# A change to a kernel

A Trainium2 kernel in raw Bass. Each change is traced through the code before it is run; then its result is given, and at the end why.

## The inputs

From the reference program:

~~~python
kernel_name = 'mk_adaln_ffn_d2_seqx_r4_a31d63'
~~~

The reference program's inputs, by name, type and shape:

~~~text
x: float32 [32, 64, 1024]
itok_B_0_15: int32 [32]
L0_cond_weights: float32 [16, 64, 64]
L0_ffn_w12: float32 [2048, 1024]
L0_ffn_b12: float32 [2048]
L0_ffn_w3: float32 [1024, 1024]
L0_ffn_b3: float32 [1024]
L1_cond_W: float32 [1024, 1024]
L1_cond_lora_A: float32 [16, 1024, 16]
L1_cond_lora_B: float32 [16, 16, 1024]
L1_ffn_W_org: float32 [1024, 1024]
L1_ffn_lora_down: float32 [8, 1024, 64]
L1_ffn_lora_up: float32 [8, 64, 1024]
L1_ffn_lora_keys: float32 [8, 128]
L1_ffn_Wq: float32 [128, 1024]
~~~

## The kernel

This version passes the check below. Parts that the changes do not touch are left out, as marked.

~~~python
from contextlib import ExitStack
import concourse.bass as bass
from concourse import mybir
from concourse.alu_op_type import AluOpType as ALU
F32 = mybir.dt.float32
F32R = mybir.dt.float32r
I32 = mybir.dt.int32
ACT = mybir.ActivationFunctionType
AX_X = mybir.AxisListType.X
P = 128
B, S, D = 32, 64, 1024
K = D // P
HALVES = 2
TOK = B * S // HALVES
TN = 512
TILES = TOK // TN
BT = TN // S
BH = TOK // S
PAIRS = BH // 2
RANK = 16
E, ER = 8, 64
KE = E * ER // P
NCOND = 16
COND = 0
UPGATE = COND + PAIRS
DOWN = UPGATE + 2 * K
LORA_A = DOWN + K
LINEAR = LORA_A + TILES
EXPERT_IN = LINEAR + K
FINAL = EXPERT_IN + KE
UNITS = FINAL + K + K // 2
USES = UNITS // 2
LOADS = USES - 1
BANK_USES = [22, 22, 21, 21, 2, 2]
FULLS = [22, 4, 21, 0, 1]
USE_UPGATE, USE_DOWN, USE_LINEAR, USE_EXPERT = 0, 8, 12, 16
USE_FINAL = [18, 18, 17, 17]
EXPERT_BANK = [0, 2, 4, 0]
EXPERT_USE = [16, 16, 1, 17]
EXPERT_FILL = [17, 17, 1, 18]
FINAL_FILL = [19, 1, 18]
KEY = 128
SCORE_SCALE = 1.0 / (S * KEY ** 0.5)
USE_XR = 0
def build(nc, x_pairs, x_t, idx, cond_w, w_upgate, b_upgate, w_down, b_down,
          w_linear, lora_a, lora_b, w_org, exp_in, exp_out, keys_t, wq_t, out_t):
    with ExitStack() as ctx:
        def sb(name, shape, dt=F32):
            return ctx.enter_context(nc.sbuf_tensor(name, shape, dt))
        def sem(name):
            return ctx.enter_context(nc.semaphore(name))
        even_hi, even_lo = sb("even_hi", [P, K, TOK], F32R), sb("even_lo", [P, K, TOK], F32R)
        odd_hi, odd_lo = sb("odd_hi", [P, K, TOK], F32R), sb("odd_lo", [P, K, TOK], F32R)
        inner = sb("inner", [P, 2, KE, TOK], F32R)
        g_hi, g_lo = inner[:, 0], inner[:, 1]
        xr = inner[:, :, 0]
        bs = inner[:, :, 1, 0:2 * TILES * P].rearrange("p h (s t m) -> p h s t m", s=2, t=TILES)
        w_hi, w_lo = sb("w_hi", [P, 2, K, P], F32R), sb("w_lo", [P, 2, K, P], F32R)
        w_raw = sb("w_raw", [P, 2, K * P])
        gathered = sb("gathered", [P, TILES, D])
        mix_hi, mix_lo = sb("mix_hi", [P, PAIRS, P], F32R), sb("mix_lo", [P, PAIRS, P], F32R)
        work = sb("work", [P, 4, TN])
        idx_sb = sb("idx_sb", [1, B], I32)
        b_up_sb = sb("b_up_sb", [P, 2 * K])
        b_dn_sb = sb("b_dn_sb", [P, K])
        keys_sb = sb("keys_sb", [P, E])
        mask = sb("mask", [P, BT])
        ident = sb("ident", [BH, BH])
        y_sum = sb("y_sum", [P, K, BH])
        q_sb = sb("q_sb", [P, BH])
        smax, sbias = sb("smax", [BH, 1]), sb("sbias", [BH, 1])
        ssum, sinv = sb("ssum", [BH, 1]), sb("sinv", [BH, 1])
        sexp = sb("sexp", [BH, E])
        coef_rows = sb("coef_rows", [BH, E, ER])
        coef = sb("coef", [P, KE, BH])
        banks = ctx.enter_context(nc.psum_tensor("banks", [P, 8, TN], F32))
        mixed = [banks[:, 4:6, :].rearrange("p a (c m) -> p (a c) m", m=P),
                 banks[:, 6:8, :].rearrange("p a (c m) -> p (a c) m", m=P)]
        router = banks[:, 7, :]
        small_loaded = sem("small_loaded")
        idx_loaded = sem("idx_loaded")
        mix_zeroed = sem("mix_zeroed")
        consts_made = sem("consts_made")
        raw_loaded = [sem(f"raw_loaded{s}") for s in range(2)]
        a_gathered = [sem(f"a_gathered{s}") for s in range(2)]
        w_hi_done = [sem(f"w_hi_done{s}") for s in range(2)]
        w_ready = [sem(f"w_ready{s}") for s in range(2)]
        unit_done = [sem(f"unit_done{s}") for s in range(2)]
        cond_gathered = sem("cond_gathered")
        mix_hi_done = sem("mix_hi_done")
        mix_ready = sem("mix_ready")
        b_gathered = sem("b_gathered")
        b_hi_done = sem("b_hi_done")
        b_split = sem("b_split")
        wq_loaded = sem("wq_loaded")
        mixed_hi_done = sem("mixed_hi_done")
        mixed_free = [sem(f"mixed_free{j}") for j in range(2)]
        bank_full = [sem(f"bank_full{b}") for b in range(5)]
        bank_free = [sem(f"bank_free{b}") for b in range(6)]
        gated_hi_done = [sem(f"gated_hi_done{t}") for t in range(TILES)]
        gated_ready = [sem(f"gated_ready{t}") for t in range(TILES)]
        xres_loaded = [sem(f"xres_loaded{t}") for t in range(TILES)]
        x1_hi_done = [sem(f"x1_hi_done{t}") for t in range(TILES)]
# ... lines 104 to 109 left out
        q_full = sem("q_full")
# ... lines 111 to 121 left out
        stored = [sem(f"stored{b}") for b in range(4)]
        passed = sem("passed")
        FIRST = 1
        def start_from_one(eng, semaphores):
            for semaphore in semaphores:
                eng.sem_inc(semaphore, FIRST)
        def wait_alone(eng, semaphore, count):
            eng.wait_ge(semaphore, count)
            eng.sem_inc(passed, 1)
        def use(h, u):
            return h * USES + u
        def load_count(h, pair, gather_seen):
            return h * LOADS + pair + 1 - gather_seen
        def tok(t):
            return slice(t * TN, (t + 1) * TN)
        def wait_group(eng, h, b, s, fills, pair):
            if b % 2 == 0:
                eng.wait_ge(bank_full[b], h * FULLS[b] + fills)
            else:
                eng.wait_ge(unit_done[s], FIRST + use(h, pair) + 1)
        def in_order(unit):
            return unit.rearrange("p k m -> p (k m)")
        def as_gathered(raw):
            return raw.rearrange("p (b k r) -> p b k r", k=K, r=RANK)
        def of_gather(unit):
            return unit.rearrange("p k (b r) -> p b k r", r=RANK)
        def chunk(buf, k, t):
            return buf[:, bass.ds(k, 1), tok(t)].rearrange("p a n -> p (a n)")
        def sync_engine(sp):
            sp.dma_start(idx_sb[:, :], idx).then_inc(idx_loaded, 16)
            sp.wait_ge(idx_loaded, 16)
            def load(h, pair, s, src, seen):
                sp.wait_ge(w_ready[s], FIRST + use(h, pair))
                sp.dma_start(w_raw[:, s, :], src).then_inc(raw_loaded[s], 16)
            def half(h):
                wait_alone(sp, q_full, FIRST + h)
                with sp.Fori(0, PAIRS) as pair:
                    for j in range(2):
                        v = sp.value_load(idx_sb[0:1, bass.ds(h * BH + pair * 2 + j, 1)],
                                          min_val=0, max_val=NCOND - 1)
                        sp.dma_start(gathered[j * S:(j + 1) * S, 0, bass.ds(pair * S, S)],
                                     cond_w[v]).then_inc(cond_gathered, 16)
                with sp.Fori(0, PAIRS // 2) as i:
                    for s in range(2):
                        load(h, COND // 2 + i, s, x_pairs[h * PAIRS + i * 2 + s], 0)
                wait_alone(sp, mix_ready, 2 * h + 2)
                wait_alone(sp, b_split, FIRST + h * K)
                for b in range(BH):
                    v = sp.value_load(idx_sb[0:1, bass.ds(h * BH + b, 1)], min_val=0, max_val=NCOND - 1)
                    r = (b % BT) * RANK
                    sp.dma_start(gathered[r:r + RANK, b // BT, :], lora_b[v]).then_inc(b_gathered, 16)
                with sp.Fori(0, K) as m:
                    for s in range(2):
                        load(h, UPGATE // 2 + m, s, w_upgate[m * 2 + s], 0)
                with sp.Fori(0, K // 2) as i:
                    for s in range(2):
                        load(h, DOWN // 2 + i, s, w_down[i * 2 + s], 0)
                for t in range(TILES):
                    wait_alone(sp, w_ready[t], FIRST + use(h, LORA_A // 2))
                    with sp.Fori(0, BT) as b:
                        v = sp.value_load(idx_sb[0:1, bass.ds(h * BH + t * BT + b, 1)],
                                          min_val=0, max_val=NCOND - 1)
                        sp.dma_start(w_raw[:, t, bass.ds(b * P, P)], lora_a[v]).then_inc(a_gathered[t], 16)
                with sp.Fori(0, K // 2) as i:
                    for s in range(2):
                        load(h, LINEAR // 2 + i, s, w_linear[i * 2 + s], 1)
                for s in range(2):
                    load(h, EXPERT_IN // 2, s, exp_in[s], 1)
                sp.wait_ge(b_split, FIRST + (h + 1) * K)
                sp.dma_start(gathered[:, 0, :], wq_t).then_inc(wq_loaded, 16)
                for s in range(2):
                    load(h, EXPERT_IN // 2 + 1, s, exp_in[2 + s], 1)
                with sp.Fori(0, 2) as q:
                    srcs = [w_org[q * 4], w_org[q * 4 + 1], exp_out[q * 2],
                            w_org[q * 4 + 2], w_org[q * 4 + 3], exp_out[q * 2 + 1]]
                    for j, src in enumerate(srcs):
                        load(h, FINAL // 2 + q * 3 + j // 2, j % 2, src, 1)
            with sp.Fori(0, HALVES) as h:
                half(h)
            load(HALVES, 0, 0, x_pairs[0], 0)
        def pool_engine(pool):
            start_from_one(pool, stored)
            for dst, src in ((b_up_sb, b_upgate), (b_dn_sb, b_down), (keys_sb, keys_t)):
                pool.dma_start(dst[:, :], src).then_inc(small_loaded, 16)
            pool.memset(mask[:, :], 1.0).then_inc(consts_made, 1)
            pool.memset(ident[:, :], 0.0).then_inc(consts_made, 1)
            pool.wait_ge(consts_made, 2)
            pool.affine_select(out=mask[:, :], in_=mask[:, :], compare_op=ALU.is_ge, fill=0.0, base=0,
                               pattern=[[-RANK, BT]], channel_multiplier=1).then_inc(consts_made, 1)
            pool.wait_ge(consts_made, 3)
            pool.affine_select(out=mask[:, :], in_=mask[:, :], compare_op=ALU.is_ge, fill=0.0, base=RANK - 1,
                               pattern=[[RANK, BT]], channel_multiplier=-1).then_inc(consts_made, 1)
            pool.affine_select(out=ident[:, :], in_=ident[:, :], compare_op=ALU.not_equal, fill=1.0, base=0,
                               pattern=[[-1, BH]], channel_multiplier=1).then_inc(consts_made, 1)
            def load_xres(h, n, t):
                pool.dma_start(work[:, t, :], x_t[n, :, bass.ds(h * TOK + t * TN, TN)]).then_inc(
                    xres_loaded[t], 16)
            def half(h):
                for t in range(TILES):
                    pool.wait_ge(bank_free[2 + t], FIRST + h * BANK_USES[2] + USE_DOWN)
                    load_xres(h, 0, t)
                with pool.Fori(0, K // 2 - 1) as i:
                    for j in range(2):
                        for t in range(TILES):
                            b = 2 * j + t
                            pool.wait_ge(bank_free[b], FIRST + h * BANK_USES[b] + USE_DOWN + i + 1)
                            load_xres(h, i * 2 + j + 1, t)
                for t in range(TILES):
                    pool.wait_ge(bank_free[t], FIRST + h * BANK_USES[t] + USE_DOWN + K // 2)
                    load_xres(h, K - 1, t)
                with pool.Fori(0, K // 2) as i:
                    for b in range(4):
                        pool.wait_ge(out_ready[b], h * (K // 2) + i + 1)
                        pool.dma_start(out_t[i * 2 + b // 2, :, bass.ds(h * TOK + (b % 2) * TN, TN)],
                                       work[:, b, :]).then_inc(out_stored[b], 16)
                    for b in range(4):
                        pool.wait_ge(out_stored[b], (h * (K // 2) + i + 1) * 16)
                        pool.sem_inc(stored[b], 1)
            with pool.Fori(0, HALVES) as h:
                half(h)
        def tensor_engine(pe):
            start_from_one(pe, unit_done + [q_full])
            def product(out, stat_hi, stat_lo, mov_hi, mov_lo, start, stop):
                pe.matmul(out, stat_hi, mov_hi, start=start, stop=False)
                pe.matmul(out, stat_hi, mov_lo, start=False, stop=False)
                return pe.matmul(out, stat_lo, mov_hi, start=False, stop=stop)
            def chunks(b, s, hi, lo, t, count=K, tile0=0, start=True, stop=True, last_wait=None):
                for k in range(count):
                    if k == count - 1 and last_wait is not None:
                        last_wait()
                    last = product(banks[:, b, :], w_hi[:, s, tile0 + k, :], w_lo[:, s, tile0 + k, :],
                                   hi[:, k, tok(t)], lo[:, k, tok(t)],
                                   start and k == 0, stop and k == count - 1)
                return last
            def half(h):
                wait_alone(pe, mix_ready, 2 * h + 2)
                with pe.Fori(0, PAIRS // 2) as i:
                    for j in range(2):
                        pe.wait_ge(w_ready[j], FIRST + use(h, COND // 2 + i) + 1)
                        pe.wait_ge(mixed_free[j], FIRST + h * (PAIRS // 2) + i)
                        mh = mix_hi[:, bass.ds(i * 2 + j, 1), :].rearrange("p a m -> p (a m)")
                        ml = mix_lo[:, bass.ds(i * 2 + j, 1), :].rearrange("p a m -> p (a m)")
                        for c in range(K):
                            last = product(mixed[j][:, c, :], w_hi[:, j, c, :], w_lo[:, j, c, :], mh, ml,
                                           True, True)
                        last.then_inc(unit_done[j], 1)
                for j in range(2):
                    wait_alone(pe, mixed_free[j], FIRST + (h + 1) * (PAIRS // 2))
                with pe.Fori(0, K) as m:
                    for s in range(2):
                        pe.wait_ge(w_ready[s], FIRST + use(h, UPGATE // 2 + m) + 1)
                        for t in range(TILES):
                            b = 2 * s + t
                            pe.wait_ge(bank_free[b], FIRST + h * BANK_USES[b] + USE_UPGATE + m)
                            chunks(b, s, even_hi, even_lo, t).then_inc(unit_done[s] if t else bank_full[b], 1)
                with pe.Fori(0, K // 2) as i:
                    for s in range(2):
                        pe.wait_ge(w_ready[s], FIRST + use(h, DOWN // 2 + i) + 1)
                        for t in range(TILES):
                            b = 2 * s + t
                            pe.wait_ge(bank_free[b], FIRST + h * BANK_USES[b] + USE_DOWN + i)
                            pe.wait_ge(gated_ready[t], h * K + K - 1)
                            chunks(b, s, odd_hi, odd_lo, t,
                                   last_wait=lambda: pe.wait_ge(gated_ready[t], h * K + K),
                                   ).then_inc(unit_done[s] if t else bank_full[b], 1)
                for t in range(TILES):
                    pe.wait_ge(w_ready[t], FIRST + use(h, LORA_A // 2) + 1)
                    pe.wait_ge(x1_ready[t], h * K + K - 1)
                    chunks(4 + t, t, even_hi, even_lo, t,
                           last_wait=lambda: pe.wait_ge(x1_ready[t], h * K + K),
                           ).then_inc(unit_done[t], 1)
                with pe.Fori(0, K // 2) as i:
                    for s in range(2):
                        pe.wait_ge(w_ready[s], FIRST + use(h, LINEAR // 2 + i) + 1)
                        for t in range(TILES):
                            b = 2 * s + t
                            pe.wait_ge(bank_free[b], FIRST + h * BANK_USES[b] + USE_LINEAR + i)
                            chunks(b, s, even_hi, even_lo, t, stop=False)
                            pe.wait_ge(xr_ready[t], h + 1)
                            product(banks[:, b, :], bs[:, 0, s, t], bs[:, 1, s, t], xr[:, 0, tok(t)],
                                    xr[:, 1, tok(t)], False, True).then_inc(unit_done[s] if t else bank_full[b], 1)
                for e in range(KE):
                    s = e % 2
                    pe.wait_ge(w_ready[s], FIRST + use(h, EXPERT_IN // 2 + e // 2) + 1)
                    for t in range(TILES):
                        b = EXPERT_BANK[e] + t
                        if e in (0, 1, 3):
                            pe.wait_ge(bank_free[b], FIRST + h * BANK_USES[b] + EXPERT_USE[e])
                        pe.wait_ge(bank_free[t], FIRST + h * BANK_USES[t] + USE_EXPERT)
                        chunks(b, s, odd_hi, odd_lo, t,
                               last_wait=lambda: pe.wait_ge(bank_free[2 + t], FIRST + h * BANK_USES[2] + USE_EXPERT),
                               ).then_inc(unit_done[s] if t else bank_full[b], 1)
                        if e == 1 and t == 0:
                            pe.wait_ge(q_copied, h + 1)
                            pe.wait_ge(small_loaded, 48)
                            pe.matmul(router[0:BH, 32:32 + E], q_sb[:, :], keys_sb[:, :],
                                      start=True, stop=True).then_inc(scores_full, 1)
                    if e == 0:
                        pe.wait_ge(wq_loaded, (h + 1) * 16)
                        for k in range(K):
                            last = pe.matmul(router[:, 0:BH], gathered[:, 0, k * P:(k + 1) * P],
                                             y_sum[:, k, :], start=(k == 0), stop=(k == K - 1))
                        last.then_inc(q_full, 1)
                    if e == 1:
                        pe.wait_ge(rows_done, h + 1)
                        pe.wait_ge(consts_made, 5)
                        for k in range(KE):
                            rows = coef_rows[:, 2 * k:2 * k + 2, :].rearrange("b e r -> b (e r)")
                            last = pe.matmul(router[:, 64 + k * BH:64 + (k + 1) * BH], rows, ident[:, :],
                                             start=True, stop=True)
                        last.then_inc(coef_full, 1)
                with pe.Fori(0, 2) as q:
                    for j in range(6):
                        s = j % 2
                        pe.wait_ge(w_ready[s], FIRST + use(h, FINAL // 2 + q * 3 + j // 2) + 1)
                        if j % 3 < 2:
                            for t in range(TILES):
                                b = 2 * (j % 3) + t
                                pe.wait_ge(bank_free[b], FIRST + h * BANK_USES[b] + USE_FINAL[b] + q * 2 + j // 3)
                                last = chunks(b, s, odd_hi, odd_lo, t, stop=False)
                            if t == TILES - 1:
                                last.then_inc(unit_done[s], 1)
                        else:
                            for b in range(4):
                                pe.wait_ge(g_ready[b % 2], (h + 1) * KE)
                                last = chunks(b, s, g_hi, g_lo, b % 2, count=KE, tile0=KE * (b // 2),
                                              start=False)
                                last.then_inc(unit_done[s] if b == 3 else bank_full[b], 1)
            with pe.Fori(0, HALVES) as h:
                half(h)
        def scalar_engine(act):
            def split(h, pair, s, seen=0, gather=False):
                if gather:
                    act.wait_ge(a_gathered[s], (h + 1) * BT * 16)
                else:
                    act.wait_ge(raw_loaded[s], load_count(h, pair, seen) * 16)
                act.wait_ge(unit_done[s], FIRST + use(h, pair))
                raw, hi = w_raw[:, s, :], w_hi[:, s, :, :]
                act.copy(of_gather(hi) if gather else in_order(hi), as_gathered(raw) if gather else raw
                         ).then_inc(w_hi_done[s], 1)
            def half(h):
                act.wait_ge(mix_zeroed, 1)
                act.wait_ge(cond_gathered, (h + 1) * BH * 16)
                for j in range(2):
                    r = slice(j * S, (j + 1) * S)
                    act.copy(mix_hi[r, :, r], gathered[r, 0, 0:PAIRS * S].rearrange("p (a d) -> p a d", a=PAIRS)
                             ).then_inc(mix_hi_done, 1)
                act.wait_ge(bank_free[3], FIRST + h * BANK_USES[3])
                with act.Fori(0, PAIRS // 2) as i:
                    for j in range(2):
                        split(h, COND // 2 + i + j, 1 - j)
                        act.wait_ge(unit_done[j], FIRST + use(h, COND // 2 + i) + 1)
                        act.copy(even_hi[:, :, bass.ds((i * 2 + j) * P, P)], mixed[j]).then_inc(mixed_hi_done, 1)
                act.wait_ge(small_loaded, 48)
                for t in range(TILES):
                    act.wait_ge(stored[t], FIRST + h * (K // 2))
                with act.Fori(0, K) as m:
                    split(h, UPGATE // 2 + m, 1)
                    for t in range(TILES):
                        wait_group(act, h, t, 0, USE_UPGATE + m + 1, UPGATE // 2 + m)
                        act.sem_inc(passed, 1)
                        act.activation(work[:, t, :], banks[:, t, :], ACT.Silu,
                                       bias=b_up_sb[:, bass.ds(m, 1)]).then_inc(bank_free[t], 1)
                    split(h, UPGATE // 2 + m + 1, 0)
                    for t in range(TILES):
                        act.wait_ge(bank_free[2 + t], FIRST + h * BANK_USES[2] + USE_UPGATE + m + 1)
                        act.copy(chunk(odd_hi, m, t),
                                 work[:, 2 + t, :]).then_inc(gated_hi_done[t], 1)
                def down(i, last):
                    for s in range(2):
                        if s == 0:
                            split(h, DOWN // 2 + i, 1)
                        else:
                            split(h, DOWN // 2 + i + 1, 0, gather=last)
                        for t in range(TILES):
                            b = 2 * s + t
                            act.wait_ge(bank_free[b], FIRST + h * BANK_USES[b] + USE_DOWN + i + 1)
                            act.copy(chunk(even_hi, i * 2 + s, t),
                                     work[:, 2 + t, :]).then_inc(x1_hi_done[t], 1)
                with act.Fori(0, K // 2 - 1) as i:
                    down(i, False)
                down(K // 2 - 1, True)
                def split_linear(pair, s, n):
                    act.wait_ge(unit_done[s], FIRST + use(h, pair))
                    act.copy(bs[:, 0, s], gathered[:, :, bass.ds(n * P, P)]).then_inc(b_hi_done, 1)
                    split(h, pair, s, seen=1)
                act.wait_ge(b_gathered, (h + 1) * BH * 16)
                split(h, LORA_A // 2, 1, gather=True)
                for t in range(TILES):
                    if t == 1:
                        split_linear(LINEAR // 2, 0, 0)
                    act.wait_ge(bank_free[4 + t], FIRST + h * BANK_USES[4] + USE_XR + 1)
                    act.copy(xr[:, 0, tok(t)], work[:, 2 + t, :]).then_inc(xr_hi_done[t], 1)
                def linear(i, last):
                    for s in range(2):
# ... lines 417 to 422 left out
                        for t in range(TILES):
                            b = 2 * s + t
                            wait_group(act, h, b, s, USE_LINEAR + i + 1, LINEAR // 2 + i)
                            act.copy(chunk(odd_hi, i * 2 + s, t),
                                     banks[:, b, :]).then_inc(y_hi_done[t], 1)
                with act.Fori(0, K // 2 - 1) as i:
                    linear(i, False)
# ... lines 430 to 435 left out
                def expert_hi(e):
                    for t in range(TILES):
                        b = EXPERT_BANK[e] + t
                        act.wait_ge(bank_free[b], FIRST + h * BANK_USES[b] + EXPERT_USE[e] + 1)
                        act.copy(g_hi[:, e, tok(t)], work[:, 2 + t, :]).then_inc(g_hi_done[t], 1)
                expert_hi(0)
                split(h, EXPERT_IN // 2 + 1, 1, seen=1)
                expert_hi(1)
                split(h, FINAL // 2, 0, seen=1)
                expert_hi(2)
                expert_hi(3)
                with act.Fori(0, 2) as q:
                    for j in range(1, 7):
                        split(h, FINAL // 2 + q * 3 + j // 2, j % 2, seen=1)
            split(0, 0, 0)
            with act.Fori(0, HALVES) as h:
                half(h)
        def vector_engine(dve):
            start_from_one(dve, w_ready + [b_split] + mixed_free + bank_free)
            def lo(out, value, hi):
                return dve.tensor_tensor(out, value, hi.bitcast(F32), ALU.subtract)
            def split(h, pair, s, gather=False):
                dve.wait_ge(w_hi_done[s], use(h, pair) + 1)
                view, raw = (of_gather, as_gathered(w_raw[:, s, :])) if gather else (in_order, w_raw[:, s, :])
                lo(view(w_lo[:, s, :, :]), raw, view(w_hi[:, s, :, :])).then_inc(w_ready[s], 1)
            dve.memset(mix_hi[:, :, :].bitcast(F32), 0.0).then_inc(mix_zeroed, 1)
            dve.memset(mix_lo[:, :, :].bitcast(F32), 0.0).then_inc(mix_zeroed, 1)
            dve.wait_ge(mix_zeroed, 2)
            def half(h):
                for j in range(2):
                    dve.wait_ge(mix_hi_done, 2 * h + j + 1)
                    r = slice(j * S, (j + 1) * S)
                    lo(mix_lo[r, :, r], gathered[r, 0, 0:PAIRS * S].rearrange("p (a d) -> p a d", a=PAIRS),
                       mix_hi[r, :, r]).then_inc(mix_ready, 1)
                with dve.Fori(0, PAIRS // 2) as i:
                    for j in range(2):
                        split(h, COND // 2 + i + j, 1 - j)
                        dve.wait_ge(mixed_hi_done, h * PAIRS + i * 2 + j + 1)
                        cols = bass.ds((i * 2 + j) * P, P)
                        lo(even_lo[:, :, cols], mixed[j], even_hi[:, :, cols]).then_inc(mixed_free[j], 1)
                dve.wait_ge(small_loaded, 48)
                for t in range(TILES):
                    wait_alone(dve, stored[2 + t], FIRST + h * (K // 2))
                with dve.Fori(0, K) as m:
                    split(h, UPGATE // 2 + m, 1)
                    split(h, UPGATE // 2 + m + 1, 0)
                    for t in range(TILES):
                        dve.wait_ge(bank_free[t], FIRST + h * BANK_USES[t] + USE_UPGATE + m + 1)
                        wait_group(dve, h, 2 + t, 1, USE_UPGATE + m + 1, UPGATE // 2 + m)
                        dve.scalar_tensor_tensor(out=work[:, 2 + t, :], in0=banks[:, 2 + t, :],
                                                 scalar=b_up_sb[:, bass.ds(m + K, 1)], in1=work[:, t, :],
                                                 op0=ALU.add, op1=ALU.mult).then_inc(bank_free[2 + t], 1)
                        dve.wait_ge(gated_hi_done[t], h * K + m + 1)
                        lo(chunk(odd_lo, m, t), work[:, 2 + t, :], chunk(odd_hi, m, t)).then_inc(
                            gated_ready[t], 1)
                def down(i, last):
                    for s in range(2):
                        split(h, DOWN // 2 + i + s, 1 - s, gather=last and s == 1)
                        for t in range(TILES):
# ... lines 495 to 497 left out
                            dve.scalar_tensor_tensor(out=work[:, 2 + t, :], in0=banks[:, b, :],
                                                     scalar=b_dn_sb[:, bass.ds(n, 1)], in1=work[:, t, :],
                                                     op0=ALU.add, op1=ALU.add).then_inc(bank_free[b], 1)
                            dve.wait_ge(x1_hi_done[t], h * K + n + 1)
                            lo(chunk(even_lo, n, t), work[:, 2 + t, :], chunk(even_hi, n, t)).then_inc(
                                x1_ready[t], 1)
                with dve.Fori(0, K // 2 - 1) as i:
                    down(i, False)
                down(K // 2 - 1, True)
                def split_linear(pair, s, n):
                    dve.wait_ge(b_hi_done, h * K + n + 1)
                    lo(bs[:, 1, s], gathered[:, :, bass.ds(n * P, P)], bs[:, 0, s]).then_inc(b_split, 1)
                    split(h, pair, s)
                split(h, LORA_A // 2, 1, gather=True)
# ... lines 512 to 558 left out
                def expert(e):
                    for t in range(TILES):
                        b = EXPERT_BANK[e] + t
                        wait_group(dve, h, b, e % 2, EXPERT_FILL[e], EXPERT_IN // 2 + e // 2)
                        dve.tensor_tensor(work[:, 2 + t, :].rearrange("p (b n) -> p b n", n=S),
                                          banks[:, b, :].rearrange("p (b n) -> p b n", n=S),
                                          coef[:, e, t * BT:(t + 1) * BT].unsqueeze(2).to_broadcast([P, BT, S]),
                                          ALU.mult).then_inc(bank_free[b], 1)
                        dve.wait_ge(g_hi_done[t], h * KE + e + 1)
                        lo(g_lo[:, e, tok(t)], work[:, 2 + t, :], g_hi[:, e, tok(t)]).then_inc(g_ready[t], 1)
# ... lines 569 to 597 left out
            def _(sp):
                sync_engine(sp)
            @block.gpsimd
            def _(pool):
                pool_engine(pool)
            @block.tensor
            def _(pe):
                tensor_engine(pe)
            @block.scalar
            def _(act):
                scalar_engine(act)
            @block.vector
            def _(dve):
                vector_engine(dve)
def kernel(x, itok_B_0_15, L0_cond_weights, L0_ffn_w12, L0_ffn_b12, L0_ffn_w3, L0_ffn_b3,
# ... lines 613 to 617 left out
    def units(w):
        w = np.asarray(w)
        n = w.shape[1] // P
        return w.reshape(-1, P, n, P).transpose(2, 1, 0, 3).reshape(n, P, -1)
# ... lines 622 to 648 left out
    args = {name: nc.dram_tensor(name + "_in", a.shape, mybir.dt.from_np(a.dtype), kind="ExternalInput").ap()
            for name, a in ins.items()}
    out_t = nc.dram_tensor("out_t", (K, P, B * S), F32, kind="ExternalOutput").ap()
# ... lines 652 to 656 left out
~~~

## The check

Each version is built for the chip and then run in the instruction-level simulator with its race detector on. The run must end, and the outputs must be finite and agree with the reference within bounds. A version can fail by a data race, a semaphore race, a deadlock, NaN or inf, wrong values, a read of memory that it has not written, or a refusal by the build. The simulator fills memory that was never written with NaN and refuses most reads of bytes that still belong to an earlier tile. The race detector takes semaphore waits and drains, with what follows from them, as order. Queue order serves between TensorE's matmuls and transposes, except in the row-tile case below; on another engine it does not order a compute instruction's write after an earlier compute instruction's read, whatever the distance. It also counts as data races, when nothing orders them, two engines on one PSUM bank and 32-partition quadrant, reads included; two matmuls from different row tiles of one tiling mode into one bank and quadrant; and two Pool instructions in which different Q7 cores both read or both write the same 16 partitions, the cores being counted from each operand's start partition. A wait on an engine's compute instruction covers its earlier compute instructions. Most reads of SBUF or PSUM bytes last written under another tensor's name are refused, padding included.

## Change 1, to the kernel above

~~~diff
--- before.py
+++ after.py
@@ -21,8 +21,8 @@
 E, ER = 8, 64
 KE = E * ER // P
 NCOND = 16
-COND = 0
-UPGATE = COND + PAIRS
+SHARE = 6
+UPGATE = 0
 DOWN = UPGATE + 2 * K
 LORA_A = DOWN + K
 LINEAR = LORA_A + TILES
@@ -57,10 +57,12 @@
         bs = inner[:, :, 1, 0:2 * TILES * P].rearrange("p h (s t m) -> p h s t m", s=2, t=TILES)
         w_hi, w_lo = sb("w_hi", [P, 2, K, P], F32R), sb("w_lo", [P, 2, K, P], F32R)
         w_raw = sb("w_raw", [P, 2, K * P])
+        x_raw = sb("x_raw", [P, 2, K * P])
         gathered = sb("gathered", [P, TILES, D])
-        mix_hi, mix_lo = sb("mix_hi", [P, PAIRS, P], F32R), sb("mix_lo", [P, PAIRS, P], F32R)
+        x_slots = [x_raw[:, 0, :], x_raw[:, 1, :], gathered[:, 0, :], gathered[:, 1, :]]
+        mix = sb("mix", [P, PAIRS, P])
         work = sb("work", [P, 4, TN])
-        idx_sb = sb("idx_sb", [1, B], I32)
+        idx_sb = sb("idx_sb", [1, B + BH], I32)
         b_up_sb = sb("b_up_sb", [P, 2 * K])
         b_dn_sb = sb("b_dn_sb", [P, K])
         keys_sb = sb("keys_sb", [P, E])
@@ -74,27 +76,27 @@
         coef_rows = sb("coef_rows", [BH, E, ER])
         coef = sb("coef", [P, KE, BH])
         banks = ctx.enter_context(nc.psum_tensor("banks", [P, 8, TN], F32))
-        mixed = [banks[:, 4:6, :].rearrange("p a (c m) -> p (a c) m", m=P),
-                 banks[:, 6:8, :].rearrange("p a (c m) -> p (a c) m", m=P)]
+        mixed = [banks[:, 4 + 2 * j:6 + 2 * j, :].rearrange("p a (c m) -> p (a c) m", m=P) for j in range(2)]
         router = banks[:, 7, :]
         small_loaded = sem("small_loaded")
         idx_loaded = sem("idx_loaded")
         mix_zeroed = sem("mix_zeroed")
         consts_made = sem("consts_made")
         raw_loaded = [sem(f"raw_loaded{s}") for s in range(2)]
+        x_loaded = [sem(f"x_loaded{c}") for c in range(4)]
         a_gathered = [sem(f"a_gathered{s}") for s in range(2)]
         w_hi_done = [sem(f"w_hi_done{s}") for s in range(2)]
         w_ready = [sem(f"w_ready{s}") for s in range(2)]
         unit_done = [sem(f"unit_done{s}") for s in range(2)]
         cond_gathered = sem("cond_gathered")
-        mix_hi_done = sem("mix_hi_done")
-        mix_ready = sem("mix_ready")
+        cond_begun = sem("cond_begun")
         b_gathered = sem("b_gathered")
         b_hi_done = sem("b_hi_done")
         b_split = sem("b_split")
         wq_loaded = sem("wq_loaded")
-        mixed_hi_done = sem("mixed_hi_done")
-        mixed_free = [sem(f"mixed_free{j}") for j in range(2)]
+        mixed_full = [sem(f"mixed_full{j}") for j in range(2)]
+        h_hi_done = sem("h_hi_done")
+        h_ready = [sem(f"h_ready{j}") for j in range(2)]
         bank_full = [sem(f"bank_full{b}") for b in range(5)]
         bank_free = [sem(f"bank_free{b}") for b in range(6)]
         gated_hi_done = [sem(f"gated_hi_done{t}") for t in range(TILES)]
@@ -147,35 +149,39 @@
             return unit.rearrange("p k (b r) -> p b k r", r=RANK)
         def chunk(buf, k, t):
             return buf[:, bass.ds(k, 1), tok(t)].rearrange("p a n -> p (a n)")
+        def gather_mixing(eng, half, js, semaphore, pairs=(0, PAIRS)):
+            with eng.Fori(*pairs) as pair:
+                for j in js:
+                    v = eng.value_load(idx_sb[0:1, bass.ds(half * BH + pair * 2 + j, 1)],
+                                       min_val=0, max_val=NCOND - 1)
+                    r = slice(j * S, (j + 1) * S)
+                    eng.dma_start(mix[r, bass.ds(pair, 1), r].rearrange("p a m -> p (a m)"),
+                                  cond_w[v]).then_inc(semaphore, 16)
         def sync_engine(sp):
-            sp.dma_start(idx_sb[:, :], idx).then_inc(idx_loaded, 16)
-            sp.wait_ge(idx_loaded, 16)
+            sp.dma_start(idx_sb[:, 0:B], idx).then_inc(idx_loaded, 16)
+            sp.dma_start(idx_sb[:, B:B + BH], idx[:, 0:BH]).then_inc(idx_loaded, 16)
+            sp.wait_ge(idx_loaded, 32)
+            sp.wait_ge(mix_zeroed, 1)
+            gather_mixing(sp, 0, (0, 1), cond_begun, (SHARE, PAIRS))
             def load(h, pair, s, src, seen):
                 sp.wait_ge(w_ready[s], FIRST + use(h, pair))
                 sp.dma_start(w_raw[:, s, :], src).then_inc(raw_loaded[s], 16)
             def half(h):
+                for s in range(2):
+                    load(h, UPGATE // 2, s, w_upgate[s], 0)
                 wait_alone(sp, q_full, FIRST + h)
-                with sp.Fori(0, PAIRS) as pair:
-                    for j in range(2):
-                        v = sp.value_load(idx_sb[0:1, bass.ds(h * BH + pair * 2 + j, 1)],
-                                          min_val=0, max_val=NCOND - 1)
-                        sp.dma_start(gathered[j * S:(j + 1) * S, 0, bass.ds(pair * S, S)],
-                                     cond_w[v]).then_inc(cond_gathered, 16)
-                with sp.Fori(0, PAIRS // 2) as i:
-                    for s in range(2):
-                        load(h, COND // 2 + i, s, x_pairs[h * PAIRS + i * 2 + s], 0)
-                wait_alone(sp, mix_ready, 2 * h + 2)
                 wait_alone(sp, b_split, FIRST + h * K)
-                for b in range(BH):
-                    v = sp.value_load(idx_sb[0:1, bass.ds(h * BH + b, 1)], min_val=0, max_val=NCOND - 1)
-                    r = (b % BT) * RANK
-                    sp.dma_start(gathered[r:r + RANK, b // BT, :], lora_b[v]).then_inc(b_gathered, 16)
-                with sp.Fori(0, K) as m:
+                with sp.Fori(0, PAIRS // 4) as q:
+                    for c in range(4):
+                        sp.wait_ge(mixed_full[c % 2], FIRST + h * (PAIRS // 2) + q * (1 + c // 2))
+                        sp.dma_start(x_slots[c], x_pairs[h * PAIRS + q * 4 + c]).then_inc(x_loaded[c], 16)
+                with sp.Fori(1, K) as m:
                     for s in range(2):
                         load(h, UPGATE // 2 + m, s, w_upgate[m * 2 + s], 0)
                 with sp.Fori(0, K // 2) as i:
                     for s in range(2):
                         load(h, DOWN // 2 + i, s, w_down[i * 2 + s], 0)
+                sp.wait_ge(idx_loaded, 32)
                 for t in range(TILES):
                     wait_alone(sp, w_ready[t], FIRST + use(h, LORA_A // 2))
                     with sp.Fori(0, BT) as b:
@@ -198,9 +204,12 @@
                         load(h, FINAL // 2 + q * 3 + j // 2, j % 2, src, 1)
             with sp.Fori(0, HALVES) as h:
                 half(h)
-            load(HALVES, 0, 0, x_pairs[0], 0)
+            load(HALVES, 0, 0, w_upgate[0], 0)
         def pool_engine(pool):
             start_from_one(pool, stored)
+            pool.wait_ge(idx_loaded, 32)
+            pool.wait_ge(mix_zeroed, 1)
+            gather_mixing(pool, 0, (1,), cond_gathered, (0, SHARE))
             for dst, src in ((b_up_sb, b_upgate), (b_dn_sb, b_down), (keys_sb, keys_t)):
                 pool.dma_start(dst[:, :], src).then_inc(small_loaded, 16)
             pool.memset(mask[:, :], 1.0).then_inc(consts_made, 1)
@@ -217,6 +226,13 @@
                 pool.dma_start(work[:, t, :], x_t[n, :, bass.ds(h * TOK + t * TN, TN)]).then_inc(
                     xres_loaded[t], 16)
             def half(h):
+                for j in range(2):
+                    wait_alone(pool, mixed_full[j], FIRST + (h + 1) * (PAIRS // 2))
+                for b in range(BH):
+                    v = pool.value_load(idx_sb[0:1, bass.ds(h * BH + b, 1)], min_val=0, max_val=NCOND - 1)
+                    r = (b % BT) * RANK
+                    pool.dma_start(gathered[r:r + RANK, b // BT, :], lora_b[v]).then_inc(b_gathered, 16)
+                gather_mixing(pool, h + 1, (0, 1), cond_gathered)
                 for t in range(TILES):
                     pool.wait_ge(bank_free[2 + t], FIRST + h * BANK_USES[2] + USE_DOWN)
                     load_xres(h, 0, t)
@@ -240,7 +256,7 @@
             with pool.Fori(0, HALVES) as h:
                 half(h)
         def tensor_engine(pe):
-            start_from_one(pe, unit_done + [q_full])
+            start_from_one(pe, unit_done + mixed_full + [q_full])
             def product(out, stat_hi, stat_lo, mov_hi, mov_lo, start, stop):
                 pe.matmul(out, stat_hi, mov_hi, start=start, stop=False)
                 pe.matmul(out, stat_hi, mov_lo, start=False, stop=False)
@@ -254,24 +270,24 @@
                                    start and k == 0, stop and k == count - 1)
                 return last
             def half(h):
-                wait_alone(pe, mix_ready, 2 * h + 2)
-                with pe.Fori(0, PAIRS // 2) as i:
-                    for j in range(2):
-                        pe.wait_ge(w_ready[j], FIRST + use(h, COND // 2 + i) + 1)
-                        pe.wait_ge(mixed_free[j], FIRST + h * (PAIRS // 2) + i)
-                        mh = mix_hi[:, bass.ds(i * 2 + j, 1), :].rearrange("p a m -> p (a m)")
-                        ml = mix_lo[:, bass.ds(i * 2 + j, 1), :].rearrange("p a m -> p (a m)")
-                        for c in range(K):
-                            last = product(mixed[j][:, c, :], w_hi[:, j, c, :], w_lo[:, j, c, :], mh, ml,
-                                           True, True)
-                        last.then_inc(unit_done[j], 1)
-                for j in range(2):
-                    wait_alone(pe, mixed_free[j], FIRST + (h + 1) * (PAIRS // 2))
+                wait_alone(pe, cond_gathered, (h * BH + SHARE) * 16)
+                with pe.Fori(0, PAIRS // 4) as q:
+                    for c in range(4):
+                        j, i = c % 2, q * 2 + c // 2
+                        pe.wait_ge(x_loaded[c], (h * (PAIRS // 4) + q + 1) * 16)
+                        pe.wait_ge(h_ready[j], FIRST + h * (PAIRS // 2) + i)
+                        matrix = mix[:, bass.ds(q * 4 + c, 1), :].rearrange("p a m -> p (a m)")
+                        for k in range(K):
+                            last = pe.matmul(mixed[j][:, k, :], x_slots[c][:, k * P:(k + 1) * P], matrix,
+                                             start=True, stop=True)
+                        last.then_inc(mixed_full[j], 1)
                 with pe.Fori(0, K) as m:
                     for s in range(2):
                         pe.wait_ge(w_ready[s], FIRST + use(h, UPGATE // 2 + m) + 1)
                         for t in range(TILES):
                             b = 2 * s + t
+                            for j in range(2):
+                                pe.wait_ge(h_ready[j], FIRST + h * (PAIRS // 2) + (t + 1) * (PAIRS // 4))
                             pe.wait_ge(bank_free[b], FIRST + h * BANK_USES[b] + USE_UPGATE + m)
                             chunks(b, s, even_hi, even_lo, t).then_inc(unit_done[s] if t else bank_full[b], 1)
                 with pe.Fori(0, K // 2) as i:
@@ -347,34 +363,29 @@
                                 last = chunks(b, s, g_hi, g_lo, b % 2, count=KE, tile0=KE * (b // 2),
                                               start=False)
                                 last.then_inc(unit_done[s] if b == 3 else bank_full[b], 1)
+            pe.wait_ge(cond_begun, (2 * PAIRS - SHARE) * 16)
             with pe.Fori(0, HALVES) as h:
                 half(h)
         def scalar_engine(act):
             def split(h, pair, s, seen=0, gather=False):
+                raw = w_raw[:, s, :]
                 if gather:
                     act.wait_ge(a_gathered[s], (h + 1) * BT * 16)
                 else:
                     act.wait_ge(raw_loaded[s], load_count(h, pair, seen) * 16)
                 act.wait_ge(unit_done[s], FIRST + use(h, pair))
-                raw, hi = w_raw[:, s, :], w_hi[:, s, :, :]
+                hi = w_hi[:, s, :, :]
                 act.copy(of_gather(hi) if gather else in_order(hi), as_gathered(raw) if gather else raw
                          ).then_inc(w_hi_done[s], 1)
             def half(h):
-                act.wait_ge(mix_zeroed, 1)
-                act.wait_ge(cond_gathered, (h + 1) * BH * 16)
-                for j in range(2):
-                    r = slice(j * S, (j + 1) * S)
-                    act.copy(mix_hi[r, :, r], gathered[r, 0, 0:PAIRS * S].rearrange("p (a d) -> p a d", a=PAIRS)
-                             ).then_inc(mix_hi_done, 1)
                 act.wait_ge(bank_free[3], FIRST + h * BANK_USES[3])
                 with act.Fori(0, PAIRS // 2) as i:
                     for j in range(2):
-                        split(h, COND // 2 + i + j, 1 - j)
-                        act.wait_ge(unit_done[j], FIRST + use(h, COND // 2 + i) + 1)
-                        act.copy(even_hi[:, :, bass.ds((i * 2 + j) * P, P)], mixed[j]).then_inc(mixed_hi_done, 1)
+                        act.wait_ge(mixed_full[j], FIRST + h * (PAIRS // 2) + i + 1)
+                        act.copy(even_hi[:, :, bass.ds((i * 2 + j) * P, P)], mixed[j]).then_inc(h_hi_done, 1)
+                for t in range(TILES):
+                    act.wait_ge(stored[t], FIRST + h * (K // 2))
                 act.wait_ge(small_loaded, 48)
-                for t in range(TILES):
-                    act.wait_ge(stored[t], FIRST + h * (K // 2))
                 with act.Fori(0, K) as m:
                     split(h, UPGATE // 2 + m, 1)
                     for t in range(TILES):
@@ -447,35 +458,31 @@
                 with act.Fori(0, 2) as q:
                     for j in range(1, 7):
                         split(h, FINAL // 2 + q * 3 + j // 2, j % 2, seen=1)
+            act.wait_ge(idx_loaded, 32)
+            act.wait_ge(mix_zeroed, 1)
+            gather_mixing(act, 0, (0,), cond_begun, (0, SHARE))
             split(0, 0, 0)
             with act.Fori(0, HALVES) as h:
                 half(h)
         def vector_engine(dve):
-            start_from_one(dve, w_ready + [b_split] + mixed_free + bank_free)
+            start_from_one(dve, w_ready + [b_split] + h_ready + bank_free)
             def lo(out, value, hi):
                 return dve.tensor_tensor(out, value, hi.bitcast(F32), ALU.subtract)
             def split(h, pair, s, gather=False):
                 dve.wait_ge(w_hi_done[s], use(h, pair) + 1)
-                view, raw = (of_gather, as_gathered(w_raw[:, s, :])) if gather else (in_order, w_raw[:, s, :])
+                raw = w_raw[:, s, :]
+                view, raw = (of_gather, as_gathered(raw)) if gather else (in_order, raw)
                 lo(view(w_lo[:, s, :, :]), raw, view(w_hi[:, s, :, :])).then_inc(w_ready[s], 1)
-            dve.memset(mix_hi[:, :, :].bitcast(F32), 0.0).then_inc(mix_zeroed, 1)
-            dve.memset(mix_lo[:, :, :].bitcast(F32), 0.0).then_inc(mix_zeroed, 1)
-            dve.wait_ge(mix_zeroed, 2)
+            dve.memset(mix[:, :, :], 0.0).then_inc(mix_zeroed, 1)
             def half(h):
-                for j in range(2):
-                    dve.wait_ge(mix_hi_done, 2 * h + j + 1)
-                    r = slice(j * S, (j + 1) * S)
-                    lo(mix_lo[r, :, r], gathered[r, 0, 0:PAIRS * S].rearrange("p (a d) -> p a d", a=PAIRS),
-                       mix_hi[r, :, r]).then_inc(mix_ready, 1)
                 with dve.Fori(0, PAIRS // 2) as i:
                     for j in range(2):
-                        split(h, COND // 2 + i + j, 1 - j)
-                        dve.wait_ge(mixed_hi_done, h * PAIRS + i * 2 + j + 1)
+                        dve.wait_ge(h_hi_done, h * PAIRS + i * 2 + j + 1)
                         cols = bass.ds((i * 2 + j) * P, P)
-                        lo(even_lo[:, :, cols], mixed[j], even_hi[:, :, cols]).then_inc(mixed_free[j], 1)
+                        lo(even_lo[:, :, cols], mixed[j], even_hi[:, :, cols]).then_inc(h_ready[j], 1)
+                for t in range(TILES):
+                    wait_alone(dve, stored[2 + t], FIRST + h * (K // 2))
                 dve.wait_ge(small_loaded, 48)
-                for t in range(TILES):
-                    wait_alone(dve, stored[2 + t], FIRST + h * (K // 2))
                 with dve.Fori(0, K) as m:
                     split(h, UPGATE // 2 + m, 1)
                     split(h, UPGATE // 2 + m + 1, 0)
~~~

### Trace

1. Hunks in order.
- Constants: COND goes, SHARE=6 arrives, UPGATE=0. With PAIRS=8 and K=8: DOWN=16, LORA_A=24, LINEAR=26, EXPERT_IN=34, FINAL=38, UNITS=50, USES=25, LOADS=24.
- Buffers: x_raw new; `mix` (F32) replaces mix_hi/mix_lo; x_slots also aliases both halves of gathered; idx_sb widens to 48.
- Semaphores: x_loaded[4], cond_begun, mixed_full, h_hi_done and h_ready arrive; mix_ready, mix_hi_done, mixed_hi_done and mixed_free go.
- gather_mixing: shared by SP, ACT and Pool, writes `mix` by DMA.
- SP: first upgate loads move before the x loads; lora_b gathers move to Pool.
- PE: plain fp32 mixing matmuls, new waits in the upgate loop.
- ACT and DVE: mixing loops without splits, one memset of `mix`; stored/small_loaded waits reordered.

2. Space. Large tensors: 4×32768 + inner 32768 + w_hi/w_lo 16384 + w_raw, x_raw, gathered and work at 8192 each + mix 4096 = 217088 bytes. Printed small tensors add about 3.3 KB, about 220.4 KB in all, against 229376 active bytes. The earlier version already held 212992 plus small ones, above the 208 KiB figure, so that figure was not binding in this build. Growth is 4 KiB. Some doubt stays about the builder's exact limit, with about 8.9 KB below the active size.

3. Weight pipeline counts. Do loads and splits still pair? SP issues `load(h, UPGATE // 2, s, w_upgate[s], 0)` and then m from 1 to 7, so pairs 0..7; down 8..11; lora_a is use 12; linear 13..16; experts 17, 18; final 19..24. That is 25 uses and 24 loads. ACT's last split in FINAL, q=1, j=6, has pair 19+3+3=25, s=0, count h·24+25, which equals (h+1)·24+1: the next half's first load. SP issues that load before its q_full wait, and `load(HALVES, 0, 0, w_upgate[0], 0)` serves the last half. In the upgate loop the splits are (m,1) and (m+1,0), ending at pair 8 = DOWN//2. The DVE prologue split lies in omitted lines, as do parts of linear and the finals.

4. The first mix fill. Memset on DVE increments mix_zeroed to 1; SP, ACT and Pool each wait for 1 and for idx_loaded 32 before gathering. SP gathers pairs 6, 7 with both j: 4 DMAs. ACT gathers pairs 0..5, j=0: 6. Both use cond_begun: 10×16=160, and PE waits `(2 * PAIRS - SHARE) * 16` = 160, the grand total, so no subset of increments meets it. Pool gathers j=1 of pairs 0..5: 6×16=96; PE at h=0 waits (0+6)·16=96. Every diagonal block is covered once; off-diagonal zeros come from the memset.

5. The second mix fill. Pool waits mixed_full[0] and [1] ≥ 1+4(h+1), so all eight mixing products have read `mix`; it then gathers half h+1, 16 DMAs. PE at h=1 waits (16+6)·16=352 = 96+256. Can those increments meet the h=0 wait early? They follow mixed_full=5, which PE produces only after that wait. At h=1 the gather reads indices 32..47, filled by the second idx DMA, inside the 48 columns, and its values stay in range. No matmul reads that fill.

6. x slots. Slot c waits `FIRST + h * (PAIRS // 2) + q * (1 + c // 2)`. At h=0, q=0 it is 1, met at once; at q=1 it is 2 for c=0,1 (product i=0 finished) and 3 for c=2,3 (i=1 finished). At h=1, q=0 it is 5, all earlier products. x_loaded reaches 16 then 32 per half, matching (2h+q+1)·16, one transfer in flight per semaphore, as the Trainium skill demands when it warns that two DMAs in flight on one semaphore can fill each other's count.

7. gathered as slots 2 and 3. At h=1 its earlier contents are lora_b rows and wq. SP first waits q_full ≥ 2, the router product that read wq, and b_split ≥ 9, DVE's last split, which itself waited for ACT's copies. Later, Pool's lora_b gathers wait mixed_full for all products, so both PE reads and x arrivals precede the overwrite. b_gathered for half 1 cannot overlap ACT's half-0 wait, because x loads of half 1 already need b_split 9.

8. PSUM banks 4 to 7 across halves. PE no longer waits mix_ready, which used to follow all of DVE's previous half. At h=1, i=0, `h_ready[j]` ≥ 5 is already met from the first half. Is the last reader of banks 4, 5 and 7 then unordered? Expert e=2 uses banks 4, 5, read by DVE in expert(2); e=3's lo raises g_ready. PE in FINAL waits `g_ready[b % 2], (h + 1) * KE` for both t before its accumulating expert products, and those precede the next half's mixing. A wait on DVE's instruction covers its earlier reads. Bank 7 holds scores and coefficients; the coefficient copy must precede expert multiplies that consume `coef`, though its own lines are omitted. This is the tightest place, and g_ready closes it for what is printed.

9. Mixing handshake. i=0, j=0: PE raises mixed_full[0] to 2, ACT waits 2, copies even_hi, h_hi_done=1; DVE waits 1, writes even_lo, h_ready[0]=2; PE's i=1 waits 2. Middle trip, i=2, j=1: h_hi_done target 6, PE waits h_ready[1] ≥ 3. Last, i=3, j=1: target 8. ACT and DVE never share banks: DVE reads mixed[j] after ACT finished it, while ACT moves to the other two banks.

10. even buffers. Upgate at t=0 waits h_ready ≥ 1+4h+2 for both j, pairs 0..3, tokens 0..511; t=1 waits 1+4h+4. Overwrites at h=1 follow mixed_full of a PE instruction later than linear's reads; DVE's reads of even_hi in the down stage precede through x1_ready.

11. Operands. Stationary [128,128] and moving [128,128], both F32 in SBUF, into 128 PSUM columns with start and stop set; the router already uses F32 matmuls. Each group is a single matmul, so a clear of has_written in the bank harms no neighbour: the skill says bits, not data, are cleared. The mix DMA slice with a unit middle dim has the form of `chunk`. No cast or transpose, so any DMA issuer is legal.

12. Cycles? SP reaches x loads after upgate loads of use 0; at h=1 those need only FINAL splits. ACT's split(0,0,0) needs only SP's first load. Pool's half start waits on mixing, which needs SP, PE, ACT and DVE but no later Pool work. Its small_loaded DMAs and consts are issued before that wait. ACT's and DVE's reordered constant waits add no edge. Nothing circular appears.

13. Weighing. No fault found in printed lines. The riskiest new access is PE's write of banks 4 to 7 at the second half without mix_ready, closed by `pe.wait_ge(g_ready[b % 2], (h + 1) * KE)`. Residual doubts are the space limit and omitted router lines. The forecast is a pass.

Verdict before the run: it passes the check (chance of passing: 83 in 100).

### Result

The version passed the check.

## Why change 1 passed

A near version deadlocked:

~~~text
DeadlockException: Deadlock detected!
simulate(): machine quiescent with 6 timeline(s) still parked — deadlock:
  Core 0: ACT waits for SP, SP waits for PE, PE waits for DVE, DVE waits for ACT.
  The program has branches, so an instruction said to be still to come may never run.
  Core 0: ACT is stuck at I-2307 (EventSemaphore, just before kernel.py:376): raw_loaded0 (Sem104) is 0 and must be >= 16. SP I-199 (DMACopy, kernel.py:168) would add 16, but comes 10 instructions after I-3599, where SP is stuck; 8 more instructions would add to it.
[cut]
~~~

From that version to this one:

~~~diff
--- before.py
+++ after.py
@@ -168,4 +168,6 @@
                 sp.dma_start(w_raw[:, s, :], src).then_inc(raw_loaded[s], 16)
             def half(h):
+                for s in range(2):
+                    load(h, UPGATE // 2, s, w_upgate[s], 0)
                 wait_alone(sp, q_full, FIRST + h)
                 wait_alone(sp, b_split, FIRST + h * K)
@@ -174,5 +176,5 @@
                         sp.wait_ge(mixed_full[c % 2], FIRST + h * (PAIRS // 2) + q * (1 + c // 2))
                         sp.dma_start(x_slots[c], x_pairs[h * PAIRS + q * 4 + c]).then_inc(x_loaded[c], 16)
-                with sp.Fori(0, K) as m:
+                with sp.Fori(1, K) as m:
                     for s in range(2):
                         load(h, UPGATE // 2 + m, s, w_upgate[m * 2 + s], 0)
~~~

The easiest place to break it was ACT's prologue `split(0, 0, 0)`, which stands before ACT's mixing copies and needs `raw_loaded[0]` at 16. SP now issues `load(h, UPGATE // 2, s, w_upgate[s], 0)` at the top of each half, ahead of every `mixed_full` wait, so the split can finish and the copies can start.

In the near version the loads of m = 0 came after the x loop. The message shows ACT with `raw_loaded0` at 0, needing 16, and the SP DMA that would add it still behind SP's blocked wait. SP is likely at q = 1, c = 2: that wait wants `mixed_full[0]` ≥ 3, the i = 1 product. PE needs `h_ready[0]` ≥ 2 for it, DVE needs `h_hi_done` ≥ 1 first, and ACT raises that only after the split. That is the printed ring ACT, SP, PE, DVE.

The half boundary has the same need: FINAL's last split is pair 25 and waits for the next half's first load. `sp.Fori(1, K)` keeps that load from being issued twice. The rule comes from the code, confirmed by the message: a load that an engine awaits before its mixing work may not queue behind waits on that work.

On a chip. No chip run of this version is shown, and a pass in the simulator leaves that open.

The trace in hindsight. The forecast was right. Step 12 decided it: SP's first load comes before the x loads, and ACT's split needs it. Step 3 had already placed that load before the `q_full` wait and counted FINAL's last split as the next half's first load.

Step 12 is false in "needs only SP's first load": the split also waits `unit_done[0]` ≥ 1, which PE's `start_from_one` raises. That adds no cycle. It never followed the ring through `mixed_full` and `h_ready`, though steps 6 and 9 hold its numbers.

The result settles step 2's doubt about space for this build. Step 3's DVE prologue split and step 8's coefficient copy rested on left-out lines.

To carry over. When a prefetch is moved on an in-order queue that also carries handshake waits, check that each load a consumer awaits before its part of the handshake is issued ahead of the waits that depend on that consumer, at the start and at the loop boundary.
